# A change to a kernel

A Trainium2 kernel in raw Bass. Each change is traced through the code before it is run; then its result is given, and at the end why.

## The inputs

From the reference program:

~~~python
kernel_name = 'mk_decoder_preln_d1_seqx_r8_c6dde1'
~~~

The reference program's inputs, by name, type and shape:

~~~text
x: float32 [32, 64, 256]
ctx_1024: float32 [32, 64, 128]
fside_BxSx2_0: float32 [32, 64, 2]
L0_attn_Wq: float32 [256, 2048]
L0_attn_bq: float32 [2048]
L0_attn_Wk: float32 [256, 128]
L0_attn_bk: float32 [128]
L0_attn_Wv: float32 [256, 128]
L0_attn_bv: float32 [128]
L0_attn_Wo: float32 [2048, 256]
L0_attn_bo: float32 [256]
L0_xattn_Wq: float32 [256, 256]
L0_xattn_Wkv: float32 [128, 512]
L0_xattn_Wout: float32 [256, 256]
L0_xattn_bout: float32 [256]
L0_ffn_gate_w: float32 [16, 256]
L0_ffn_expert_up_w: float32 [16, 352, 256]
L0_ffn_expert_down_w: float32 [16, 256, 176]
L0_ffn_shared_up_w: float32 [704, 256]
L0_ffn_shared_down_w: float32 [256, 352]
~~~

## The kernel

This version passes the check below. Parts that the changes do not touch are left out, as marked.

~~~python
from contextlib import ExitStack
import concourse.bass as bass
from concourse import mybir
ALU = mybir.AluOpType
ACT = mybir.ActivationFunctionType
AX = mybir.AxisListType
F32 = mybir.dt.float32
BF16 = mybir.dt.bfloat16
I32 = mybir.dt.int32
U32 = mybir.dt.uint32
P = 128
D = 256
C2 = D // P
SEQ = 64
TOK = 2048
T = TOK // P
# ... lines 17 to 19 left out
INTER = 176
HALF_I = INTER // 2
SI = 352
SC = (SI + P - 1) // P
SIP = SC * P
# ... lines 25 to 27 left out
INLOOP = 10
# ... lines 29 to 42 left out
def decoder_kernel(nc, x, ctxT, pos, wk, wv, bk, bv, wo, bo, xwq, xwk, xwv, xwout, xbout, gate, upw, downw,
                   supw, sdownw, identity, identity_b, head_mask, inject_rows, before, rope_freq, region_base, iota_e,
                   token_ids, pad_rows, tile_ids, ones_f, ones_b, out):
    with ExitStack() as ctx:
        def sb(name, shape, dt=F32):
            return ctx.enter_context(nc.sbuf_tensor(name, shape, dt))
        def sem(name):
            return ctx.enter_context(nc.semaphore(name))
        routed = nc.dram_tensor("routed", [PAD_TILE + P, ROW], F32).ap()
        acc = [nc.dram_tensor(f"acc{k}", [ACC, D], F32).ap() for k in range(2)]
        scores = ctx.enter_context(nc.psum_tensor("scores", [P, 2048], F32))
        B4, B5, B6, B7 = (ctx.enter_context(nc.psum_tensor(f"bank{k}", [P, 512], F32)) for k in range(4, 8))
        SB = [scores[:, 512 * k:512 * k + 512] for k in range(4)]
        ident = sb("ident", [P, P])
# ... lines 57 to 69 left out
        wk_s = sb("wk_s", [P, C2, P])
        wv_s = sb("wv_s", [P, C2, P])
        bk_s = sb("bk_s", [P, 1])
        bv_s = sb("bv_s", [P, 1])
        wosum = sb("wosum", [P, D])
        bo_s = sb("bo_s", [P, D])
        xwq_s = sb("xwq_s", [P, C2, 2, D])
        xwk_s = sb("xwk_s", [P, 2, D])
        xwv_s = sb("xwv_s", [P, D])
        xwout_s = sb("xwout_s", [P, C2, D])
        xbout_s = sb("xbout_s", [P, D])
        gate_s = sb("gate_s", [P, C2, E])
        up_s = sb("up_s", [P, E, C2, 2 * INTER])
        down_s = sb("down_s", [HALF_I, E, 2, D])
        sup_s = sb("sup_s", [P, C2, 2, SIP])
        sdown_s = sb("sdown_s", [P, SC, D])
        xres = sb("xres", [P, T, D])
        xn3T_all = sb("xn3T_all", [P, T, D])
        cosT = sb("cosT", [P, TOK])
        sinT = sb("sinT", [P, TOK])
        prob = sb("prob", [P, 2048])
        probT = sb("probT", [P, 16, P])
        ctxK = sb("ctxK", [P, P])
        ctxV = sb("ctxV", [P, 2, 2, SEQ])
        st = [sb(f"st{k}", [P, 6]) for k in range(3)]
        ln = [(sb(f"mv{k}", [P, 2]), sb(f"lnv{k}", [P, 1]), sb(f"rs{k}", [P, 1]), sb(f"nt{k}", [P, 2]),
               sb(f"rstd{k}", [P, 1])) for k in range(3)]
        xn1 = sb("xn1", [P, D])
        xn1T = sb("xn1T", [P, D])
# ... lines 99 to 113 stand in the diff
        qr = sb("qr", [P, 2, P])
        qs = sb("qs", [P, 2, P])
        qT = sb("qT", [P, 2, P])
        kr = sb("kr", [P, 2, P])
        ks = sb("ks", [P, 2, P])
        kT = sb("kT", [P, 2, P])
        kblk = sb("kblk", [P, 2, 2, 4, SEQ])
        hmask4 = sb("hmask4", [P, 4])
        vblk = sb("vblk", [P, 2, 16, 32])
        onesblk = sb("onesblk", [P, 2, 32])
# ... lines 124 to 161 left out
        tail_f = sb("tail_f", [1, E])
        tail_i = sb("tail_i", [1, E], I32)
        fl1 = sb("fl1", [P, E + 1])
        ce = sb("ce", [P, E])
        cpad = sb("cpad", [P, E])
        cfl = sb("cfl", [P, E])
        nt = sb("nt", [P, 2 * E])
        tend = sb("tend", [P, 2 * E])
        past = sb("past", [P, 2 * E])
        jump = sb("jump", [P, 2 * E])
# ... lines 172 to 178 stand in the diff
        xgT = xn1T
        sil = xn1[:, 0:INTER]
        act_ = xn2[:, 0:INTER]
        aT = xn2T[0:HALF_I, :].rearrange("p (c q) -> p c q", c=2)
        spare = {(eng.engine, k): eng.alloc_register(f"count{k}")
                 for eng in (nc.vector, nc.gpsimd, nc.tensor) for k in range(2)}
        e_of = [nc.tensor.alloc_register(f"expert{k}") for k in range(4)]
        block = ctx.enter_context(nc.Block())
        S = {name: sem(name) for name in (
            "aT_ev aTp_done a_done acc_zeroed agg0 agg1 agg2 angle_step av_done bn0 bn1 bn2 c1_in "
# ... lines 189 to 199 stand in the diff
        S.update({f"xg_in{k}": sem(f"xg_in{k}") for k in range(RING)})
        S.update({f"added{k}": sem(f"added{k}") for k in range(2)})
        S.update({f"fin{q}_in{k}": sem(f"fin{q}_in{k}") for q in range(2) for k in range(4)})
        def tile_of(buf, t):
            return buf[:, bass.ds(t, 1), :].rearrange("p a d -> p (a d)")
        def hold(eng, count, k=0):
            if isinstance(count, int):
                return count
            eng.reg_add(spare[eng.engine, k], count, 0)
            return spare[eng.engine, k]
# ... lines 210 to 212 left out
        def fin_part(k, q):
            if q == EARLY:
                return xn3T_all[:, FT * k:FT * (k + 1), :]
            return (cosT, prob)[k // 2][:].rearrange("p (t d) -> p t d", d=D)[:, FT * (k % 2):FT * (k % 2) + FT, :]
        def wosum_half(eng, h, name):
            wob, other = prob[:], probT[:].rearrange("p c q -> p (c q)")
            o = 1024 * h
            eng.wait_ge(S["wo_in"], 32)
            eng.tensor_tensor(wob[:, o:o + 1024], wob[:, o:o + 1024], other[:, o:o + 1024], op=ALU.add).then_inc(S[name], 1)
            for k, w in enumerate((512, 256)):
                eng.wait_ge(S[name], k + 1)
                eng.tensor_tensor(wob[:, o:o + w], wob[:, o:o + w], wob[:, o + w:o + 2 * w], op=ALU.add).then_inc(S[name], 1)
        def first(t):
            return isinstance(t, int) and t == 0
# ... lines 227 to 245 left out
        def _(sp):
            sp.dma_start(ident[:], identity).then_inc(S["w1_in"], 16)
            sp.dma_start(xres[:, 0:2, :], x[0:2 * P, :].rearrange("(t p) d -> p t d", p=P)).then_inc(S["x0_in"], 16)
            sp.dma_start(wk_s[:], wk.rearrange("(c p) n -> p c n", p=P)).then_inc(S["w1_in"], 16)
            sp.dma_start(wv_s[:], wv.rearrange("(c p) n -> p c n", p=P)).then_inc(S["w1_in"], 16)
            sp.dma_start(bk_s[:], bk.rearrange("(p a) -> p a", a=1)).then_inc(S["w1_in"], 16)
            sp.dma_start(bv_s[:], bv.rearrange("(p a) -> p a", a=1)).then_inc(S["w1_in"], 16)
            sp.dma_start(bo_s[:], bo.partition_broadcast(P)).then_inc(S["w1_in"], 16)
            sp.dma_start(hmask[:], head_mask).then_inc(S["w1_in"], 16)
            sp.dma_start(xwk_in.rearrange("p (v n) -> p v n", v=2), xwk.rearrange("v p n -> p v n")).then_inc(S["w1_in"], 16)
            sp.dma_start(prob[:].rearrange("p (h n) -> p h n", n=D),
# ... lines 257 to 263 left out
            sp.dma_start(xres[:, 2:T, :], x[2 * P:TOK, :].rearrange("(t p) d -> p t d", p=P)).then_inc(S["c1_in"], 16)
# ... lines 265 to 297 left out
            sp.dma_start(routed[PAD_TILE:PAD_TILE + P, :], pad[:]).then_inc(S["pads_done"], 16)
            sp.wait_ge(S["tab_done"], 1)
# ... lines 300 to 303 left out
            sp.wait_ge(S["tail_done"], 1)
            for e in range(E):
                end = sp.value_load(tail_i[0:1, e:e + 1], min_val=e * REGION, max_val=e * REGION + TOK)
                sp.dma_start(routed[bass.ds(end, P), :], pad[:]).then_inc(S["pads_done"], 16)
            sp.wait_ge(S["pads_done"], 16 * (E + 1))
# ... lines 309 to 322 left out
            for k in range(4):
                sp.wait_ge(S["fin_add"], k + 1)
                sp.dma_start(out[FT * P * k:FT * P * (k + 1), :].rearrange("(t p) d -> p t d", p=P),
                             xres[:, FT * k:FT * (k + 1), :]).then_inc(S["out_done"], 16)
            sp.wait_ge(S["out_done"], 64)
        @block.gpsimd
        def _(pool):
            pool.memset(zeros[:], 0.0).then_inc(S["zero_set"], 1)
            pool.memset(p1[:], 0.0).then_inc(S["zero_set"], 1)
# ... lines 332 to 339 left out
                    o = 16 * half + 8 * hp
                    pool.memset(onesblk[64 * hp:64 * hp + 64, half, o:o + 8], 1.0).then_inc(S["vblk_set"], 1)
            pool.wait_ge(S["vblk_set"], 6)
            wosum_half(pool, 0, "wosumP_step")
            pool.wait_ge(S["w1_in"], 128)
            pool.tensor_tensor(hmask4[:], hmask[:, 0:4], hmask[:, 4:8], op=ALU.add).then_inc(S["hmask4_done"], 1)
            pool.wait_ge(S["hmask4_done"], 1)
            pool.wait_ge(S["x0_in"], 16)
            def next_xbo(t):
# ... lines 349 to 354 stand in the diff
                if live(3):
                    pool.wait_ge(S["xn3T_ev"], d + 1)
                    pool.tensor_copy(tile_of(xn3T_all, d), xn3T[:]).then_inc(S["xn3T_kept"], 1)
                    pool.wait_ge(S["xn3_done"], d + 1)
                    if not first(d):
                        pool.wait_ge(S["scattered"], d * 16 * TOPK)
                    pool.tensor_copy(xrow[:, 0:D], xn3[:]).then_inc(S["row_done"], 1)
                    pool.tensor_copy(xrow[:, D:D + 1].bitcast(I32), tokid[:, bass.ds(d, 1)]).then_inc(S["tok_done"], 1)
                if live(0):
                    pool.wait_ge(S["ks_done"], n + 1)
                    pool.tensor_tensor(kT[:], kr[:], ks[:], op=ALU.add).then_inc(S["kT_done"], 1)
                    pool.wait_ge(S["kT_done"], n + 1)
                    if not first(n):
                        pool.wait_ge(S["turned_done"], n)
                    pool.tensor_tensor(kblk[:].rearrange("p f b h k -> p (f b) h k"),
                                       kT[:].rearrange("p f (b k) -> p (f b) k", k=SEQ)[:, :, None, :].to_broadcast([P, 4, 4, SEQ]),
                                       hmask4[:, None, :, None].to_broadcast([P, 4, 4, SEQ]), op=ALU.mult).then_inc(S["kblk_done"], 1)
                if live(3):
                    pool.wait_ge(S["row_done"], d + 1)
                    pool.wait_ge(S["tok_done"], d + 1)
# ... lines 375 to 383 left out
                if live(1):
                    pool.wait_ge(S["x1_done"], b + 1)
# ... lines 386 to 389 left out
                    pool.tensor_tensor(xbout1[:], tile_of(xres, b), xbout_s[:], op=ALU.add).then_inc(S["xbout_done"], 1)
            loop1(pool, step)
            pool.wait_ge(S["acc_zeroed"], 32 * (ACC // P))
            def add(t, k, seen):
# ... lines 394 to 399 left out
                pool.indirect_dma_start(acc[k % 2], bass.IndirectOffsetOnAxis(ap=xg[k][:, D:D + 1].bitcast(I32), axis=0),
                                        y[k], None, compute_op=ALU.add).then_inc(S[f"added{k % 2}"], 16)
            for k in range(RING):
                add(k, k, None if k < 2 else 16 * (k // 2))
            with pool.Fori(1, RINGS - 1) as g:
                for k in range(RING):
                    add(g * RING + k, k, g * 16 * (RING // 2) + 16 * (k // 2))
            for k in range(LAST):
                g = RINGS - 1
                add(g * RING + k, k, g * 16 * (RING // 2) + 16 * (k // 2))
        @block.scalar
        def _(act):
            act.dma_start(freq[:], rope_freq).then_inc(S["pos_in"], 16)
            act.dma_start(posb, pos).then_inc(S["pos_in"], 16)
            act.preload_act_table_set("natural_log_exp_and_others")
            def rsqrt(k, t):
                mv, lnv, rs, _, _ = ln[k]
                act.wait_ge(S[LN[k]["agg"]], t + 1)
                act.activation(lnv[:], mv[:, 1:2], ACT.Ln, bias=EPS).then_inc(S[LN[k]["lnv"]], 1)
                act.wait_ge(S[LN[k]["lnv"]], t + 1)
                act.activation(rs[:], lnv[:], ACT.Exp, scale=-0.5).then_inc(S[LN[k]["rs0"]], 1)
# ... lines 421 to 431 stand in the diff
            for v in range(2):
                act.activation(xwk_s[:, v, :].rearrange("p (f r m) -> p f r m", f=2, m=32),
                               by_rows(xwk_in)[:, v, :, :, :], ACT.Copy).then_inc(S["xwk_set"], 1)
            next_qkv(0)
            def probabilities(t, h):
                act.wait_ge(S["inj_done"], 2 * t + 1 + h)
                if h == 0 and not first(t):
                    act.wait_ge(S["av_done"], t)
                if first(t):
                    act.wait_ge(S["wosum_done"], 1)
                act.activation(probT_flat[:, 1024 * h:1024 * h + 1024], scores[:, 1024 * h:1024 * h + 1024],
                               ACT.Exp, scale=XSCALE).then_inc(S["prob_done"], 1)
            def shared_silu(t):
# ... lines 445 to 447 left out
                act.activation(sg, SB[0][:, 0:SIP], ACT.Silu).then_inc(S["sg_done"], 1)
            def step(n, live):
                a, b, c, d = n, n - 1, n - 2, n - 3
                if live(2):
                    probabilities(c, 1)
                if live(1):
                    act.wait_ge(S["xn2Tp_done"], b + 1)
                    act.activation(xn2T[:], B6[:, 0:D], ACT.Copy).then_inc(S["xn2T_ev"], 1)
                if live(0):
                    for h in range(2):
                        r = slice(SEQ * h, SEQ * h + SEQ)
# ... lines 459 to 465 stand in the diff
                    act.wait_ge(S["lsh_done"], d + 1)
                    act.activation(lex[:], lsh[:], ACT.Exp, accum_out=lsum[:]).then_inc(S["lex_done"], 1)
                if more(n):
                    rsqrt(0, n + 1)
                if first(a):
                    act.wait_ge(S["xw_in"], 80)
                    for cv in range(4):
                        act.activation(xwq_s[:, cv // 2, cv % 2, :].rearrange("p (f r m) -> p f r m", f=2, m=32),
                                       by_rows(xwq_in)[:, cv, :, :, :], ACT.Copy).then_inc(S["xwq_set"], 1)
                if early(n) is not None:
                    act.preload_act_table_set("silu_and_others")
                    shared_silu(early(n))
                    act.preload_act_table_set("natural_log_exp_and_others")
                if first(a):
                    act.wait_ge(S["angle_step"], 6)
                    act.activation(sinT[:], angle, ACT.Sin, scale=freq[:, 1:2]).then_inc(S["table_step"], 1)
                if live(0):
                    act.wait_ge(S["p1Tp_done"], a + 1)
                    act.activation(p1T[:], B5[:, 0:P], ACT.Copy).then_inc(S["p1T_ev"], 1)
# ... lines 485 to 492 stand in the diff
                    act.preload_act_table_set("natural_log_exp_and_others")
                if drain(n, 2):
                    act.preload_act_table_set("silu_and_others")
                    shared_silu(INLOOP)
                if live(2):
                    act.wait_ge(S["av_done"], c + 1)
                    if not first(c):
                        act.wait_ge(S["o2T_ev"], c)
                    act.activation(lden[:], B4[:, D:2 * D], ACT.Ln).then_inc(S["lden_done"], 1)
# ... lines 502 to 512 left out
                if live(1):
# ... lines 514 to 516 left out
                    for hp in range(2):
                        r = slice(64 * hp, 64 * hp + 64)
                        act.activation(vblk[r, :, :, :].rearrange("p b c m -> p (b c m)")
                                       .rearrange("p (g a m) -> p g a m", a=4, m=16)[:, :, 0:4:3, 8 * hp:8 * hp + 8],
                                       B5[r, :].rearrange("p (g a h d) -> p g a h d", a=2, h=2, d=HD)[:, :, :, hp, :],
                                       ACT.Copy).then_inc(S["vblk_ev"], 1)
                if live(1):
                    act.wait_ge(S["mTp_done"], b + 1)
                    act.activation(mT[:], B6[:, 0:64].bitcast(BF16), ACT.Copy).then_inc(S["mT_ev"], 1)
# ... lines 526 to 534 left out
            def transposed(k, n):
                act.wait_ge(S["xTp_done"], n)
                act.activation(xgT[:], B4[:, 0:D], ACT.Copy).then_inc(S["xgT_ev"], 1)
            def routed_tile(t, k, more):
                act.wait_ge(S["up_done"], t + 1)
                act.activation(sil, SB[0][:, 0:INTER], ACT.Silu).then_inc(S["sil_done"], 1)
# ... lines 541 to 543 left out
                act.activation(aT.rearrange("p c q -> p (c q)"), SB[2][0:HALF_I, 0:2 * P], ACT.Copy).then_inc(S["aT_ev"], 1)
# ... lines 545 to 553 left out
        def _(dve):
# ... lines 555 to 557 left out
            def ln_stats(k, t):
                dve.bn_stats(st[k][:], tile_of(xres, t)).then_inc(S[LN[k]["bn"]], 1)
            def ln_step1(k, t):
                mv, _, rs, ntm, _ = ln[k]
                dve.wait_ge(S[LN[k]["rs0"]], t + 1)
                dve.tensor_scalar(ntm[:, 0:1], mv[:, 1:2], EPS, rs[:], ALU.add, ALU.mult).then_inc(S[LN[k]["nt"]], 1)
            def ln_step2(k, t):
                _, _, rs, ntm, _ = ln[k]
                dve.wait_ge(S[LN[k]["nt"]], 2 * t + 1)
                dve.tensor_scalar(ntm[:, 1:2], ntm[:, 0:1], rs[:], -0.5, ALU.mult, ALU.mult).then_inc(S[LN[k]["nt"]], 1)
            def ln_step3(k, t):
                _, _, rs, ntm, rstd = ln[k]
                dve.wait_ge(S[LN[k]["nt"]], 2 * t + 2)
                dve.tensor_scalar(rstd[:], ntm[:, 1:2], 1.5, rs[:], ALU.add, ALU.mult).then_inc(S[LN[k]["rstd"]], 1)
            def ln_step4(k, t, dst, name):
                mv, _, _, _, rstd = ln[k]
                dve.wait_ge(S[LN[k]["rstd"]], t + 1)
                dve.tensor_scalar(dst[:], tile_of(xres, t), mv[:, 0:1], rstd[:], ALU.subtract, ALU.mult).then_inc(S[name], 1)
# ... lines 576 to 583 left out
            dve.wait_ge(S["pos_in"], 32)
# ... lines 585 to 589 left out
            turn(dve.tensor_scalar(angle, posb, freq[:, 0:1], None, ALU.mult))
            turn(dve.tensor_scalar(cosT[:], angle, 1.0 / 6.283185307179586, ROUND, ALU.mult, ALU.add))
            turn(dve.tensor_scalar(cosT[:], cosT[:], ROUND, None, ALU.subtract))
            turn(dve.scalar_tensor_tensor(sinT[:], cosT[:], -TWO_PI_HI, angle, ALU.mult, ALU.add))
            turn(dve.scalar_tensor_tensor(angle, cosT[:], -TWO_PI_LO, sinT[:], ALU.mult, ALU.add))
# ... lines 595 to 597 left out
            def best_groups(d, t, with_ln):
# ... lines 599 to 603 left out
                dve.tensor_scalar(prb[:], lex[:], lrs[:], None, ALU.mult).then_inc(S["r_step"], 1)
# ... lines 605 to 619 left out
                dve.tensor_tensor(ghot[:], gidf[:, :, None].to_broadcast([P, TOPG, GROUPS]),
                                  iota[:, None, 0:GROUPS].to_broadcast([P, TOPG, GROUPS]), op=ALU.is_equal).then_inc(S["r_step"], 1)
                after(d, 7)
                dve.tensor_tensor(gm[:], ghot[:, 0, :], ghot[:, 1, :], op=ALU.add).then_inc(S["r_step"], 1)
                after(d, 8)
                dve.tensor_tensor(msc[:].rearrange("p (g e) -> p g e", g=GROUPS), prb[:].rearrange("p (g e) -> p g e", g=GROUPS),
                                  gm[:, :, None].to_broadcast([P, GROUPS, E // GROUPS]), op=ALU.mult).then_inc(S["r_step"], 1)
            def weigh_experts(d, c, with_ln):
# ... lines 628 to 632 left out
                dve.tensor_scalar(wsum1[:], wsum[:], 1e-20, None, ALU.add).then_inc(S["r_step"], 1)
                dve.wait_ge(S["eidf_done"], d + 1)
                dve.tensor_tensor(ehot[:], eidf[:, :, None].to_broadcast([P, TOPK, E]),
                                  iota[:, None, :].to_broadcast([P, TOPK, E]), op=ALU.is_equal).then_inc(S["r_step"], 1)
# ... lines 637 to 639 left out
                dve.tensor_reduce(self32[:], ehot[:].rearrange("p k e -> p e k"), AX.X, ALU.add).then_inc(S["r_step"], 1)
# ... lines 641 to 645 left out
                dve.tensor_tensor(msel[:], msc[:], self32[:], op=ALU.mult).then_inc(S["msel_done"], 1)
# ... lines 647 to 654 left out
                dve.tensor_scalar(xrow[:, D + 1:ROW], msel[:], wrec[:], None, ALU.mult).then_inc(S["cw_done"], 1)
            def slots_products(d):
                dve.wait_ge(S["slotE_done"], d + 1)
                dve.tensor_tensor(slot4[:], ehot[:], slotE[:, None, :].to_broadcast([P, TOPK, E]), op=ALU.mult) \
# ... lines 659 to 665 left out
            def shared_product(t):
# ... lines 667 to 670 left out
                dve.tensor_tensor(saT, sg, SB[1][:, 0:SIP], op=ALU.mult).then_inc(S["saT_done"], 1)
            def shared_sum(t):
                dve.wait_ge(S["sdn_done"], t + 1)
                dve.tensor_tensor(tile_of(xres, t), (B5 if t < INLOOP else SB[2])[:, 0:D], tile_of(xres, t), op=ALU.add).then_inc(S["xs_done"], 1)
            def step(n, live):
                a, b, c, d = n, n - 1, n - 2, n - 3
                if live(0):
                    dve.wait_ge(S["s1_done"], a + 1)
                    for h in range(2):
                        r = slice(SEQ * h, SEQ * h + SEQ)
                        dve.reduce_max(mx1[r, :], B5[r, r], AX.X).then_inc(S["mx1_done"], 1)
                if live(4):
                    slots_products(n - 4)
                if live(0):
                    dve.wait_ge(S["mx1_done"], 2 * a + 2)
                    dve.tensor_scalar(nmx1[:], mx1[:], -ASCALE, None, ALU.mult).then_inc(S["nmx1_done"], 1)
# ... lines 687 to 693 left out
                if live(3):
                    dve.wait_ge(S["lmx_done"], d + 1)
                    dve.tensor_scalar(lsh[:], B6[:, 0:E], lmx[:], None, ALU.subtract).then_inc(S["lsh_done"], 1)
                if live(4):
                    slots_whole(n - 4)
                if more(n):
                    if first(n - 1):
                        dve.wait_ge(S["c1_in"], 176)
                    ln_stats(0, n + 1)
# ... lines 703 to 711 stand in the diff
                    ln_step1(0, n + 1)
                    ln_step2(0, n + 1)
                    ln_step3(0, n + 1)
                    ln_step4(0, n + 1, xn1, "xn1_done")
                if live(1):
                    dve.wait_ge(S["q_done"], b + 1)
                    rope(B6, qr, qs, b, "qs_done")
                    dve.wait_ge(S["qs_done"], b + 1)
                    dve.tensor_tensor(qT[:], qr[:], qs[:], op=ALU.add).then_inc(S["qT_done"], 1)
                if early(n) is not None:
                    shared_product(early(n))
                if live(2):
# ... lines 724 to 727 left out
                    dve.tensor_tensor(lden[:], B4[:, D:2 * D], rden[:], op=ALU.mult).then_inc(S["newton_step"], 1)
                    dve.wait_ge(S["newton_step"], 2 * c + 1)
                    dve.scalar_tensor_tensor(lden[:], lden[:], -2.0, rden[:], ALU.add, ALU.mult).then_inc(S["newton_step"], 1)
                    dve.wait_ge(S["newton_step"], 2 * c + 2)
                    dve.scalar_tensor_tensor(o2T[:], B4[:, 0:D], -1.0, lden[:], ALU.mult, ALU.mult).then_inc(S["o2T_ev"], 1)
                if drain(n, 2):
                    shared_product(INLOOP)
                if first(a):
                    wosum_half(dve, 1, "wosumD_step")
# ... lines 737 to 746 stand in the diff
                    shared_sum(early(n))
                if live(1):
                    maxima(b, 1)
                if live(2):
                    dve.wait_ge(S["wout_done"], c + 1)
                    dve.wait_ge(S["xbout_done"], c + 1)
                    dve.tensor_tensor(tile_of(xres, c), B6[:, 0:D], xbout1[:], op=ALU.add).then_inc(S["x2_done"], 1)
                if live(1):
                    dve.wait_ge(S["max_done"], 2 * b + 2)
                    dve.tensor_scalar(mstack[:, :, 0:8], mS[:], -1.0, None, ALU.mult).then_inc(S["mhi_done"], 1)
# ... lines 757 to 759 left out
                if live(1):
                    dve.wait_ge(S["mhi_done"], b + 1)
                    dve.scalar_tensor_tensor(mstack[:, :, 8:16], mS[:], -1.0, mstack[:, :, 0:8], ALU.mult, ALU.subtract) \
# ... lines 763 to 765 left out
                if live(0):
                    dve.wait_ge(S["x1_done"], a + 1)
# ... lines 768 to 789 left out
                if live(0):
                    ln_step1(1, a)
                    dve.wait_ge(S["kp_done"], a + 1)
                    if first(a):
                        dve.wait_ge(S["table_step"], 3)
# ... lines 795 to 797 left out
                    rope(B7, kr, ks, a, "ks_done")
# ... lines 799 to 807 left out
                if live(3):
                    dve.wait_ge(S["pre_done"], d + 1)
                    dve.tensor_tensor(slotE[:], B7[:, 0:E], base_e[:], op=ALU.add).then_inc(S["slotE_done"], 1)
                    if d < T - 1:
                        dve.tensor_tensor(macc[:], macc[:], sel[:], op=ALU.add).then_inc(S["macc_done"], 1)
# ... lines 813 to 818 left out
            def rope(bank, r, s_, t, s_name):
                both = bank[:].rearrange("p (f v q) -> p f v q", f=2, v=2)
                tab = lambda x: x[:, None, bass.ds(t * P, P)].to_broadcast([P, 2, P])
                dve.tensor_tensor(r[:], both[:, :, 0, :], tab(cosT), op=ALU.mult)
                dve.tensor_tensor(s_[:], both[:, :, 1, :], tab(sinT), op=ALU.mult).then_inc(S[s_name], 1)
# ... lines 824 to 834 left out
            then(dve.tensor_copy(cnt[:], B7[:, E:2 * E]))
            dve.tensor_scalar(cfl[:], cnt[:], 1.0 / P, -(P - 1.0) / (2 * P), ALU.mult, ALU.add)
            then(dve.tensor_scalar(cpad[:], cnt[:], 1.0 / P, (P - 1.0) / (2 * P), ALU.mult, ALU.add))
            dve.tensor_scalar(cfl[:], cfl[:], ROUND, None, ALU.add)
            then(dve.tensor_scalar(cpad[:], cpad[:], ROUND, None, ALU.add))
# ... lines 840 to 844 left out
            dve.tensor_scalar(jump[:, 0:E], fl1[:, 0:E], -1.0, float(REGION // P), ALU.mult, ALU.add)
            then(dve.tensor_tensor_scan(tend[:], onesf[:], nt[:], 0.0, ALU.mult, ALU.add))
            dve.scalar_tensor_tensor(jump[:, E:2 * E], fl1[:, 1:E + 1], float(REGION // P), ce[:], ALU.add, ALU.subtract)
            then(dve.tensor_scalar(past[:], tend[:], tileid[:], None, ALU.is_le))
            dve.scalar_tensor_tensor(jump[:, E - 1:E], fl1[:, 0:1], -float(E * REGION // P), jump[:, E - 1:E], ALU.add, ALU.add)
            then(dve.reduce_sum(tcols[:, 2:3], past[:], AX.X))
            dve.tensor_scalar(tcols[:, 1:2], tcols[:, 2:3], float(E), -float(E), ALU.is_ge, ALU.mult)
            then(dve.tensor_tensor(rowt[:], past[:], jump[:], op=ALU.mult))
            dve.tensor_tensor(tcols[:, 1:2], tcols[:, 2:3], tcols[:, 1:2], op=ALU.add)
            then(dve.reduce_sum(tcols[:, 3:4], rowt[:], AX.X))
            dve.tensor_scalar(tcols[:, 1:2], tcols[:, 1:2], E - 1.0, None, ALU.min)
            then(dve.tensor_scalar(tcols[:, 0:1], tcols[:, 3:4], tileid[:], float(P), ALU.add, ALU.mult))
            dve.tensor_scalar(tcols[:, 0:1], tcols[:, 0:1], float(PAD_TILE), None, ALU.min).then_inc(S["tcols_done"], 1)
            shared_product(T - 2)
            dve.wait_ge(S["tabTp_done"], 1)
            dve.tensor_copy(tabT[:].rearrange("a b t -> a (b t)"), B5[0:1, 0:2 * P]).then_inc(S["tab_done"], 1)
            shared_sum(T - 3)
            then(dve.tensor_tensor(tail_f[:], cnt[0:1, :], base_e[0:1, :], op=ALU.add))
            dve.tensor_copy(tail_i[:], tail_f[:]).then_inc(S["tail_done"], 1)
# ... lines 864 to 866 left out
            dve.wait_ge(S["tab_done"], 1)
            def gated(t):
                dve.wait_ge(S["sil_done"], t + 1)
                dve.tensor_tensor(act_, sil, SB[0][:, INTER:2 * INTER], op=ALU.mult).then_inc(S["a_done"], 1)
            def weighted(t, k):
                dve.wait_ge(S["dn_done"], t + 1)
                e = dve.value_load(tabT[0:1, 1, bass.ds(t, 1)], min_val=0, max_val=E - 1)
                dve.tensor_scalar(y[k], SB[1][:, 0:D], xg[k][:, bass.ds(e + (D + 1), 1)], None, ALU.mult).then_inc(S["y_done"], 1)
# ... lines 875 to 886 left out
            for q, name in ((EARLY, "fin_step"), (LATE, "fin_add")):
                for k in range(4):
# ... lines 889 to 891 left out
                    part = xres[:, FT * k:FT * (k + 1), :]
                    dve.tensor_tensor(part, part, fin_part(k, q), op=ALU.add).then_inc(S[name], 1)
        @block.tensor
        def _(pe):
            pe.wait_ge(S["w1_in"], 128)
            def transpose2(bank, src):
                for h in range(2):
                    last = pe.transpose(bank[:, h * P:h * P + P], src[:, h * P:h * P + P], ident[:])
                return last
            def av(f):
                for s_ in range(2):
                    q = slice(SEQ * s_, SEQ * s_ + SEQ)
                    for o, weights in ((0, lambda cc: vblk[:, s_, cc, :]), (D, lambda cc: onesblk[:, cc % 2, :])):
                        o += P * f + SEQ * s_
                        for half in range(2):
                            for j in range(4):
                                cc = 8 * f + 2 * j + half
                                last = pe.matmul(B4[32 * j:32 * j + 32, o:o + SEQ], weights(cc), probT[:, cc, q],
                                                 start=half == 0, stop=half == 1)
                return last
            def turned_scores_of():
                for f in range(2):
                    for j in range(2):
                        for s_ in range(2):
                            q = slice(SEQ * s_, SEQ * s_ + SEQ)
                            for r_ in range(4):
                                g = slice(32 * r_, 32 * r_ + 32)
                                o = D * f + P * j + SEQ * s_
                                last = pe.matmul(SB[r_][:, o:o + SEQ],
                                                 kblk[g, f, s_, 2 * j:2 * j + 2, :].rearrange("p h k -> p (h k)"), qT[g, f, q],
                                                 start=f == 0 and j == 0 and s_ == 0, stop=False, skip_group_check=True)
                return last
            def less_maxima(half):
                for o in range(0, 512, P):
                    for r_ in (2 * half, 2 * half + 1):
                        g = slice(32 * r_, 32 * r_ + 32)
                        last = pe.matmul(SB[r_][:, o:o + P], inj[g, o:o + P], mT[g, :], start=False, stop=True,
                                         skip_group_check=True)
                return last
            def next_xn1T(t):
                pe.wait_ge(S["xn1_done"], t + 1)
                transpose2(B4, xn1).then_inc(S["xn1Tp_done"], 1)
            def scores_of():
                for f in range(2):
                    for s_ in range(2):
                        q = slice(SEQ * s_, SEQ * s_ + SEQ)
                        for r_ in range(4):
                            g = slice(32 * r_, 32 * r_ + 32)
                            last = pe.matmul(SB[r_][q, D * f:D * f + D], qT[g, f, q],
# ... lines 941 to 954 stand in the diff
                    if not first(t):
                        pe.wait_ge(S[("sg_done", "saT_done")[v]], t)
                    for j in range(SC):
                        for h in range(C2):
                            last = pe.matmul(SB[v][:, j * P:j * P + P], sup_s[:, h, v, j * P:j * P + P],
                                             xn3T_all[:, bass.ds(t, 1), h * P:h * P + P].rearrange("p a q -> p (a q)"),
                                             start=h == 0, stop=h == 1)
                    last.then_inc(S[name], 1)
            def shared_down(t):
                pe.wait_ge(S["saT_done"], t + 1)
                if not first(t):
                    pe.wait_ge(S["xs_done"], t)
                for j in range(SC):
                    last = pe.matmul((B5 if t < INLOOP else SB[2])[:, 0:D], saT[:, j * P:j * P + P], sdown_s[:, j, :], start=j == 0, stop=j == SC - 1)
                last.then_inc(S["sdn_done"], 1)
            def step(n, live):
                a, b, c, d = n, n - 1, n - 2, n - 3
                if live(0):
                    pe.wait_ge(S["kT1_ev"], a + 1)
                    pe.wait_ge(S["vT1_ev"], a + 1)
# ... lines 975 to 981 stand in the diff
                    for h in range(C2):
                        last = pe.matmul(B6[:, 0:E], xn3T[:, h * P:h * P + P], gate_s[:, h, :], start=h == 0, stop=h == 1)
                    last.then_inc(S["gate_done"], 1)
                if live(1):
                    if first(b):
                        pe.wait_ge(S["xw_in"], 80)
                        pe.wait_ge(S["c1_in"], 176)
                    pe.wait_ge(S["xn2_done"], b + 1)
                    if live(3):
                        pe.wait_ge(S["lsh_done"], d + 1)
                    elif not first(b):
                        pe.wait_ge(S["mT_ev"], b)
                    transpose2(B6, xn2).then_inc(S["xn2Tp_done"], 1)
                if live(2):
# ... lines 996 to 1002 stand in the diff
                if drain(n, 2):
                    shared_up(INLOOP)
                if early(n) is not None:
                    if first(early(n)):
                        pe.wait_ge(S["sw_in"], 32)
                    pe.wait_ge(S["prob_done"], 2 * c + 1)
                    shared_up(early(n))
                if live(1):
                    pe.wait_ge(S["xn2T_ev"], b + 1)
                    if first(b):
                        pe.wait_ge(S["xwq_set"], 4)
                    for f in range(2):
                        for v in range(2):
                            o = (2 * f + v) * P
                            for h in range(C2):
                                last = pe.matmul(B6[:, o:o + P], xwq_s[:, h, v, f * P:f * P + P], xn2T[:, h * P:h * P + P],
# ... lines 1019 to 1041 stand in the diff
                    if not first(b):
                        pe.wait_ge(S["prob_done"], 2 * b)
                    if early(n) is not None:
# ... lines 1045 to 1051 stand in the diff
                if drain(n, 2):
                    shared_up(INLOOP + 1)
                    shared_down(INLOOP)
                if live(2):
                    pe.wait_ge(S["o2T_ev"], c + 1)
                    if live(1):
                        pe.wait_ge(S["qs_done"], b + 1)
                    else:
                        pe.wait_ge(S["lsh_done"], d + 1)
                    for h in range(C2):
                        last = pe.matmul(B6[:, 0:D], o2T[:, h * P:h * P + P], xwout_s[:, h, :], start=h == 0, stop=h == 1)
                    last.then_inc(S["wout_done"], 1)
                if more(n):
# ... lines 1065 to 1071 stand in the diff
                    if early(n) is not None:
                        pe.wait_ge(S["xs_done"], early(n) + 1)
                    if live(2):
                        pe.wait_ge(S["av_done"], c + 1)
                    for s_ in range(2):
                        last = pe.matmul(B5[:, D * s_:D * s_ + D], ctxV[:, s_, :, :].rearrange("c h k -> c (h k)"),
                                         xwv_s[:], start=True, stop=True)
                    last.then_inc(S["v_done"], 1)
                if live(0):
                    pe.wait_ge(S["ctxK_in"], 16 * (a + 1))
                    pe.wait_ge(S["x1_done"], a + 1)
                    if first(a):
                        pe.wait_ge(S["xwk_set"], 2)
                    for f in range(2):
                        for v in range(2):
                            o = (2 * f + v) * P
                            last = pe.matmul(B7[:, o:o + P], xwk_s[:, v, f * P:f * P + P], ctxK[:], start=True, stop=True)
                    last.then_inc(S["kp_done"], 1)
                if live(1):
                    pe.wait_ge(S["max_done"], 2 * b + 2)
                    turned_scores_of().then_inc(S["turned_done"], 1)
# ... lines 1093 to 1113 left out
                if live(3):
# ... lines 1115 to 1118 left out
                    pe.matmul(B7[:, 0:E], tri[:], sel[:], start=True, stop=False)
                    last = pe.matmul(B7[:, 0:E], ones[:], macc[:], start=False, stop=True)
                    if d == T - 1:
                        pe.matmul(B7[:, E:2 * E], ones[:], sel[:], start=True, stop=False)
                        last = pe.matmul(B7[:, E:2 * E], ones[:], macc[:], start=False, stop=True)
                    last.then_inc(S["pre_done"], 1)
# ... lines 1125 to 1130 left out
            pe.wait_ge(S["tcols_done"], 1)
            pe.matmul(B5[0:1, 0:P], tcols[:, 0:1], ident[:], start=True, stop=True)
            pe.matmul(B5[0:1, P:2 * P], tcols[:, 1:2], ident[:], start=True, stop=True).then_inc(S["tabTp_done"], 1)
# ... lines 1134 to 1137 left out
            pe.wait_ge(S["tab_done"], 1)
# ... lines 1139 to 1141 left out
            def rows_in(t, k, g):
                pe.wait_ge(S[f"xg_in{k}"], (g + 1) * 16)
                transpose2(B4, xg[k]).then_inc(S["xTp_done"], 1)
            def up(t, e):
                pe.wait_ge(S["xgT_ev"], t + 1)
                for h in range(C2):
                    last = pe.matmul(SB[0][:, 0:2 * INTER], xgT[:, h * P:h * P + P],
                                     up_s[:, bass.ds(e, 1), h, :].rearrange("p a n -> p (a n)"), start=h == 0, stop=h == 1)
                last.then_inc(S["up_done"], 1)
            def down(t, e):
# ... lines 1152 to 1154 left out
                for h in range(2):
                    last = pe.matmul(SB[1][:, 0:D], aT[:, h, :], down_s[:, bass.ds(e, 1), h, :].rearrange("p a n -> p (a n)"),
                                     start=h == 0, stop=h == 1)
                last.then_inc(S["dn_done"], 1)
            def gated_T(t):
                pe.wait_ge(S["a_done"], t + 1)
                for h in range(2):
                    last = pe.transpose(SB[2][0:HALF_I, h * P:h * P + P], act_[:, h * HALF_I:h * HALF_I + HALF_I], ident[:])
                last.then_inc(S["aTp_done"], 1)
# ... lines 1164 to 1186 left out
def kernel(**inputs):
# ... lines 1188 to 1197 left out
    sup = np.zeros((D, 2, SIP), f)
    sup[:, :, :SI] = a["L0_ffn_shared_up_w"].T.reshape(D, 2, SI)
    sdown = np.zeros((SIP, D), f)
# ... lines 1201 to 1206 left out
    arrays = {
# ... lines 1208 to 1212 left out
        "xwq": swapped(a["L0_xattn_Wq"]).reshape(2, C2, P, D).transpose(2, 1, 0, 3),
        "xwk": swapped(wkv[:, :D]), "xwv": wkv[:, D:], "xwout": a["L0_xattn_Wout"], "xbout": a["L0_xattn_bout"], "gate": a["L0_ffn_gate_w"].T,
        "upw": a["L0_ffn_expert_up_w"].reshape(E, 2 * INTER, C2, P).transpose(3, 0, 2, 1),
        "downw": a["L0_ffn_expert_down_w"].reshape(E, D, 2, HALF_I).transpose(3, 0, 2, 1),
        "supw": sup.reshape(C2, P, 2, SIP).transpose(1, 0, 2, 3),
# ... lines 1218 to 1243 left out
~~~

## The check

Each version is built for the chip and then run in the instruction-level simulator with its race detector on. The run must end, and the outputs must be finite and agree with the reference within bounds. A version can fail by a data race, a semaphore race, a deadlock, NaN or inf, wrong values, a read of memory that it has not written, or a refusal by the build. The simulator fills memory that was never written with NaN and refuses most reads of bytes that still belong to an earlier tile. The race detector takes semaphore waits and drains, with what follows from them, as order. Queue order serves between TensorE's matmuls and transposes, except in the row-tile case below; on another engine it does not order a compute instruction's write after an earlier compute instruction's read, whatever the distance. It also counts as data races, when nothing orders them, two engines on one PSUM bank and 32-partition quadrant, reads included; two matmuls from different row tiles of one tiling mode into one bank and quadrant; and two Pool instructions in which different Q7 cores both read or both write the same 16 partitions, the cores being counted from each operand's start partition. A wait on an engine's compute instruction covers its earlier compute instructions. Most reads of SBUF or PSUM bytes last written under another tensor's name are refused, padding included.

## Change 1, to the kernel above

~~~diff
--- before.py
+++ after.py
@@ -99,15 +99,15 @@
         xbo = sb("xbo", [P, D])
         kT1 = sb("kT1", [P, P])
         vT1 = sb("vT1", [P, P])
-        v1 = sb("v1", [P, P])
+        u1 = sb("u1", [P, D])
+        wvT = sb("wvT", [P, D])
+        wu_s = sb("wu_s", [P, C2, D])
         mx1 = sb("mx1", [P, 1])
         nmx1 = sb("nmx1", [P, 1])
         p1 = sb("p1", [P, P])
-        p1n = sb("p1n", [P, P])
         sum1 = sb("sum1", [P, 1])
         rsum1 = sb("rsum1", [P, 1])
         p1T = sb("p1T", [P, P])
-        oT1 = sb("oT1", [P, P])
         xn2 = sb("xn2", [P, D])
         xn2T = sb("xn2T", [P, D])
         xbout1 = sb("xbout1", [P, D])
@@ -172,7 +172,7 @@
         rowt = sb("rowt", [P, 2 * E])
         tcols = sb("tcols", [P, 4])
         tabT = sb("tabT", [1, 2, P], I32)
-        sg, saT = sb("sg", [P, SIP])[:], sb("saT", [P, SIP])[:]
+        sg, saT = prob[:, 0:SIP], prob[:, SIP:2 * SIP]
         y = [cosT[:, D * k:D * k + D] for k in range(RING)]
         probT_flat = probT[:].rearrange("p c q -> p (c q)")
         xg = [(sinT, probT_flat)[k % 2][:, ROW * (k // 2):ROW * (k // 2) + ROW] for k in range(RING)]
@@ -189,11 +189,11 @@
             "ctxK_in ctxV_in cw_done dn_done eidf_done eidx_done fin_add fin_step gate_done hmask4_done inj_done kT1_ev "
             "kT_done kblk_done kp_done ks_done lex_done lmx_done lnv0 lnv1 lnv2 lsh_done mT_ev mTp_done lden_done newton_step "
             "macc_done max_done mhi_done mlo_done msel_done mx1_done nmx1_done nt0 nt1 nt2 o2T_ev "
-            "oT1_done oT1_ev out_done p1T_ev p1Tp_done p1_done p1n_done pads_done pos_in pr1_done "
+            "out_done p1T_ev p1Tp_done p1_done u_done u_ev fold_step bo2_done pads_done pos_in pr1_done "
             "pre_done prob_done qT_done q_done qkv1_done qs_done r_step rden_done row_done rs00 rs01 rs02 "
             "rstd0 rstd1 rstd2 rsum1_done rw_in s1_done s_done saT_done scattered sdn_done sel_done sg_done "
             "sil_done slot4_done slotE_done slotf_done slots_done supg_done supu_done sw_in t_step "
-            "tabTp_done tab_done tail_done table_step tcols_done tok_done turned_done up_done v1_ev vT1_ev "
+            "tabTp_done tab_done tail_done table_step tcols_done tok_done turned_done up_done vT1_ev "
             "v_done vblk_ev vblk_set w1_in wo_in wosumD_step wosumP_step wosum_done wout_done wrec_done "
             "ws_step x0_in x1_done x2_done xTp_done xbo_done xbout_done xgT_ev xn1T_ev xn1Tp_done xn1_done "
             "xn2T_ev xn2Tp_done xn2_done xn3T_ev xn3T_kept xn3Tp_done xn3_done xs_done xw_in xwk_set xwq_set y_done zero_set ").split()}
@@ -349,6 +349,7 @@
                 if not first(t):
                     pool.wait_ge(S["x1_done"], t)
                 pool.tensor_tensor(xbo[:], tile_of(xres, t), bo_s[:], op=ALU.add).then_inc(S["xbo_done"], 1)
+            pool.wait_ge(S["bo2_done"], 1)
             next_xbo(0)
             def step(n, live):
                 a, b, c, d = n, n - 1, n - 2, n - 3
@@ -421,11 +422,18 @@
             def next_xn1T(t):
                 act.wait_ge(S["xn1Tp_done"], t + 1)
                 act.activation(xn1T[:], B4[:, 0:D], ACT.Copy).then_inc(S["xn1T_ev"], 1)
+            def next_u(t):
+                act.wait_ge(S["u_done"], t + 1)
+                act.activation(u1[:], B4[:, D:2 * D], ACT.Copy).then_inc(S["u_ev"], 1)
             def next_qkv(t):
                 act.wait_ge(S["qkv1_done"], t + 1)
                 act.activation(kT1[:], B4[:, 0:P], ACT.Identity, bias=bk_s[:]).then_inc(S["kT1_ev"], 1)
                 act.activation(vT1[:], B4[:, P:2 * P], ACT.Identity, bias=bv_s[:]).then_inc(S["vT1_ev"], 1)
-                act.activation(v1[:], B4[:, 2 * P:3 * P], ACT.Copy).then_inc(S["v1_ev"], 1)
+                if first(t):
+                    act.wait_ge(S["fold_step"], 1)
+                    act.activation(wvT[:], SB[2][:, 0:D], ACT.Copy).then_inc(S["fold_step"], 1)
+                else:
+                    next_u(t)
             rsqrt(0, 0)
             next_xn1T(0)
             act.wait_ge(S["w1_in"], 128)
@@ -459,7 +467,8 @@
                         if h == 0:
                             act.wait_ge(S["nmx1_done"], a + 1)
                             if not first(a):
-                                act.wait_ge(S["p1n_done"], a)
+                                act.wait_ge(S["rsum1_done"], a)
+                                act.wait_ge(S["p1Tp_done"], a)
                         act.activation(p1[r, r], B5[r, r], ACT.Exp, bias=nmx1[r, :], scale=ASCALE,
                                        accum_out=sum1[r, :]).then_inc(S["p1_done"], 1)
                 if live(3):
@@ -485,8 +494,10 @@
                 if first(a):
                     act.activation(posb, angle, ACT.Abs).then_inc(S["table_step"], 1)
                 if live(0):
-                    act.wait_ge(S["oT1_done"], a + 1)
-                    act.activation(oT1[:], B5[:, 0:P], ACT.Identity, bias=bv_s[:]).then_inc(S["oT1_ev"], 1)
+                    if first(a):
+                        act.wait_ge(S["fold_step"], 3)
+                        act.activation(wu_s[:].rearrange("p c n -> p (c n)"), SB[0][:], ACT.Copy).then_inc(S["fold_step"], 1)
+                        next_u(0)
                 if first(a):
                     act.wait_ge(S["table_step"], 2)
                     act.activation(cosT[:], posb, ACT.Sin, scale=-1.0, bias=1.5707963267948966).then_inc(S["table_step"], 1)
@@ -703,9 +714,9 @@
                     ln_aggregate(0, n + 1)
                 if live(0):
                     dve.wait_ge(S["p1_done"], 2 * a + 2)
+                    if not first(a):
+                        dve.wait_ge(S["x1_done"], a)
                     dve.reciprocal(rsum1[:], sum1[:]).then_inc(S["rsum1_done"], 1)
-                    dve.wait_ge(S["rsum1_done"], a + 1)
-                    dve.tensor_scalar(p1n[:], p1[:], rsum1[:], None, ALU.mult).then_inc(S["p1n_done"], 1)
                 if live(3):
                     best_groups(d, n + 1, more(n))
                 elif more(n):
@@ -737,10 +748,14 @@
                     dve.wait_ge(S["wosumD_step"], 3)
                     dve.wait_ge(S["wosumP_step"], 3)
                     dve.tensor_tensor(wosum[:], prob[:, 0:D], prob[:, 1024:1024 + D], op=ALU.add).then_inc(S["wosum_done"], 1)
+                    dve.wait_ge(S["fold_step"], 3)
+                    dve.tensor_tensor(bo_s[:], SB[1][:, 0:D], bo_s[:], op=ALU.add).then_inc(S["bo2_done"], 1)
                 if live(0):
                     dve.wait_ge(S["pr1_done"], a + 1)
                     dve.wait_ge(S["xbo_done"], a + 1)
-                    dve.tensor_tensor(tile_of(xres, a), B7[:, 0:D], xbo[:], op=ALU.add).then_inc(S["x1_done"], 1)
+                    dve.wait_ge(S["rsum1_done"], a + 1)
+                    dve.scalar_tensor_tensor(tile_of(xres, a), B7[:, 0:D], rsum1[:], xbo[:], ALU.mult, ALU.add) \
+                        .then_inc(S["x1_done"], 1)
                 if live(1):
                     maxima(b, 0)
                 if early(n) is not None:
@@ -941,14 +956,28 @@
                                              kblk[g, f, s_, :, :].rearrange("p h k -> p (h k)"),
                                              start=f == 0, stop=f == 1, skip_group_check=True)
                 return last
+            def next_u(t):
+                for h in range(C2):
+                    last = pe.matmul(B4[:, D:2 * D], xn1T[:, h * P:h * P + P], wu_s[:, h, :], start=h == 0, stop=h == 1)
+                last.then_inc(S["u_done"], 1)
+            def first_u():
+                pe.wait_ge(S["fold_step"], 2)
+                pe.wait_ge(S["wosum_done"], 1)
+                for h in range(C2):
+                    pe.matmul(SB[0][:, D * h:D * h + D], wvT[:, h * P:h * P + P], wosum[:], start=True, stop=True)
+                pe.matmul(SB[1][:, 0:D], bv_s[:].to_broadcast([P, P]), wosum[:], start=True, stop=True).then_inc(S["fold_step"], 1)
+                pe.wait_ge(S["fold_step"], 4)
+                next_u(0)
             def next_qkv(t):
                 pe.wait_ge(S["xn1T_ev"], t + 1)
                 for i, w in enumerate((wk_s, wv_s)):
                     for h in range(C2):
-                        pe.matmul(B4[:, i * P:i * P + P], w[:, h, :], xn1T[:, h * P:h * P + P], start=h == 0, stop=h == 1)
-                for h in range(C2):
-                    last = pe.matmul(B4[:, 2 * P:3 * P], xn1T[:, h * P:h * P + P], wv_s[:, h, :], start=h == 0, stop=h == 1)
+                        last = pe.matmul(B4[:, i * P:i * P + P], w[:, h, :], xn1T[:, h * P:h * P + P], start=h == 0, stop=h == 1)
                 last.then_inc(S["qkv1_done"], 1)
+                if first(t):
+                    transpose2(SB[2], wv_s[:].rearrange("p c n -> p (c n)")).then_inc(S["fold_step"], 1)
+                else:
+                    next_u(t)
             def shared_up(t):
                 pe.wait_ge(S["xn3T_kept"], t + 1)
                 for v, name in ((0, "supg_done"), (1, "supu_done")):
@@ -975,7 +1004,7 @@
                     if live(2):
                         pe.wait_ge(S["vblk_ev"], 2 * b)
                     elif not first(a):
-                        pe.wait_ge(S["oT1_ev"], a)
+                        pe.wait_ge(S["p1T_ev"], a)
                     pe.matmul(B5[:, 0:P], vT1[:], kT1[:], start=True, stop=True).then_inc(S["s1_done"], 1)
                 if live(3):
                     pe.wait_ge(S["xn3T_ev"], d + 1)
@@ -996,7 +1025,7 @@
                     pe.wait_ge(S["prob_done"], 2 * c + 1)
                     pe.wait_ge(S["vblk_ev"], 2 * c + 2)
                     if live(0):
-                        pe.wait_ge(S["v1_ev"], a + 1)
+                        pe.wait_ge(S["u_ev"], a + 1)
                     else:
                         pe.wait_ge(S["o2T_ev"], c)
                     av(0)
@@ -1019,23 +1048,22 @@
                                                  start=h == 0, stop=h == 1)
                     last.then_inc(S["q_done"], 1)
                 if live(0):
-                    pe.wait_ge(S["p1n_done"], a + 1)
-                    pe.transpose(B5[:, 0:P], p1n[:], ident[:]).then_inc(S["p1Tp_done"], 1)
+                    pe.wait_ge(S["p1_done"], 2 * a + 2)
+                    pe.wait_ge(S["mx1_done"], 2 * a + 2)
+                    pe.transpose(B5[:, 0:P], p1[:], ident[:]).then_inc(S["p1Tp_done"], 1)
                 if live(2):
                     pe.wait_ge(S["prob_done"], 2 * c + 2)
                     av(1).then_inc(S["av_done"], 1)
                 if live(0):
+                    if first(a):
+                        first_u()
                     pe.wait_ge(S["p1T_ev"], a + 1)
-                    pe.matmul(B5[:, 0:P], v1[:], p1T[:], start=True, stop=True).then_inc(S["oT1_done"], 1)
-                if live(0):
-                    pe.wait_ge(S["oT1_ev"], a + 1)
+                    pe.wait_ge(S["u_ev"], a + 1)
                     if live(1):
                         pe.wait_ge(S["ks_done"], a)
                     if live(3) and not first(d):
                         pe.wait_ge(S["slotE_done"], d)
-                    if first(a):
-                        pe.wait_ge(S["wosum_done"], 1)
-                    pe.matmul(B7[:, 0:D], oT1[:], wosum[:], start=True, stop=True).then_inc(S["pr1_done"], 1)
+                    pe.matmul(B7[:, 0:D], p1T[:], u1[:], start=True, stop=True).then_inc(S["pr1_done"], 1)
                 if live(1):
                     pe.wait_ge(S["qT_done"], b + 1)
                     pe.wait_ge(S["kblk_done"], b + 1)
@@ -1045,7 +1073,7 @@
                         pe.wait_ge(S["saT_done"], early(n) + 1)
                     scores_of().then_inc(S["s_done"], 1)
                 if early(n) is not None:
-                    pe.wait_ge(S["oT1_ev"], min(n + 1, T))
+                    pe.wait_ge(S["p1T_ev"], min(n + 1, T))
                     if not live(0):
                         pe.wait_ge(S["vblk_ev"], 2 * b)
                     shared_down(early(n))
@@ -1065,7 +1093,7 @@
                     if live(2):
                         pe.wait_ge(S["o2T_ev"], c + 1)
                     else:
-                        pe.wait_ge(S["v1_ev"], a + 1)
+                        pe.wait_ge(S["u_ev"], a + 1)
                     next_xn1T(a + 1)
                 if live(1):
                     pe.wait_ge(S["ctxV_in"], 32 * (b + 1))
~~~

### Trace

1. The hunks, in order.
- Buffers: `v1`, `p1n` and `oT1` go; `u1`, `wvT` (1 KiB per partition each) and `wu_s` (2 KiB) come.
- `sg` and `saT` become `prob[:, 0:384]` and `prob[:, 384:768]`.
- Semaphores: `u_done u_ev fold_step bo2_done` replace `oT1_*`, `p1n_done`, `v1_ev`.
- Pool: `bo2_done` is waited before `next_xbo(0)`.
- ACT: `next_u` reads `B4[:, D:2 * D]`; `next_qkv` copies `wvT` from SB[2] on the first tile; the `p1` guard changes; `wu_s` is copied from SB[0].
- DVE: `p1n` goes; `rsum1` gains a wait; `bo_s` is rewritten from SB[1]; x1 becomes a `scalar_tensor_tensor`.
- PE: `next_u`, `first_u`, a shorter `next_qkv`, a `p1` transpose, one `p1T`/`u1` matmul into B7, and several wait names.

2. Space. Added: 1 + 1 + 2 KiB. Removed: `v1`, `p1n`, `oT1` at 0.5 KiB each, and `sg`, `saT` at 1.5 KiB each. The sum falls by 0.5 KiB.

3. Is the algebra the same? `transpose2(SB[2], wv_s...)` gives `wvT[n, hP+p] = wv[hP+p, n]`. With `wosum` as the moving operand, SB[0][:, D*h:] holds `(wv wosum)[hP+p, d]`, which is `wu_s[p, h, d]`. `u1 = xn1 wu` follows with K over the two halves. The old path was `(P_norm v + bv) wosum + bo + x`. The new one is `rsum1 * (p1 u1) + x + (bo + bv wosum)`. The broadcast stationary `bv_s` puts `bv wosum` on all 128 rows. Row scaling by `rsum1` commutes with the right product. The values agree.

4. Do two engines sharing `fold_step` make a semaphore race? PE takes it to 1 at the transpose; ACT waits 1 and makes 2; PE waits 2 and makes 3; ACT waits 3 and makes 4; PE waits 4. Each increment is ordered behind the one before, and the DVE wait for 3 can only be met by the PE matmul. That closes.

5. Can the new Pool wait deadlock? Pool stops at `bo2_done` after `wosum_half(pool, 0, ...)` and the `hmask4` work. DVE reaches the `bo_s` add after `wosumP_step` 3, which Pool has already given, and after `fold_step` 3. PE gives 3 in `first_u`, behind `p1_done` 2, `mx1_done` 2, `p1Tp_done` and `wosum_done`; DVE sets the last one just before its own wait. ACT's waits up to there are `nmx1_done`, `agg0`, `xw_in`, `angle_step` and `p1Tp_done`; none printed depends on Pool's xbo. No cycle is seen.

6. `sg` and `saT` in `prob`: can they overwrite the `wo` sum? ACT waits `wosum_done` in `probabilities` at the first tile, and the first early silu follows that on its queue; `wosumP_step` 3 precedes `wosum_done`, covering Pool's reads. The `saT` product is a DVE instruction behind `supu`/`sg` completions that follow from the same point. The late `fin` loads reuse `prob`; their waits are among lines left out, but the accumulations they need follow routed PE work issued after the last `shared_down`. The name is still `prob` throughout.

7. The fold's banks in the first trip. SB[2], SB[0] and SB[1] are used before any score exists. ACT's SB[2] read ends with `fold_step` 2, its SB[0] read with 4, both waited by PE. DVE's SB[1] read precedes `qT_done` 1 on the DVE queue, and `scores_of` waits `qT_done`. These close.

8. `p1`, `p1T`, `u1`, `rsum1` reuse. ACT's new `exp` waits `rsum1_done >= a` (sum1 read) and `p1Tp_done >= a` (p1 read). `p1T` is rewritten after the next `p1Tp_done`, a PE instruction later than the B7 matmul that read it; `u1` is rewritten after the next `u_done`, likewise later. `rsum1` is rewritten after `x1_done >= a`. All ordered.

9. Now B4 in `next_qkv`. The old code put `qkv1_done` on the last of all B4 writes, columns 0 to 383, so ACT read a quiet bank. The new code has
`last = pe.matmul(B4[:, i * P:i * P + P], w[:, h, :], ...)`, `last.then_inc(S["qkv1_done"], 1)`, then for t >= 1 `next_u(t)`, whose body is two `pe.matmul(B4[:, D:2 * D], ...)` with no wait in it.
At t = 0 the next PE work is the transpose into SB[2], another bank, so the first trip is clean. `first_u` writes B4 only after `fold_step` 4, which ACT issues after its `kT1` and `vT1` copies; a wait on an engine's compute instruction covers its earlier compute instructions.

10. At t = 1: PE's fourth matmul completes and `qkv1_done` becomes 2. ACT passes `act.wait_ge(S["qkv1_done"], t + 1)` and reads `B4[:, 0:P]` into `kT1`, then `B4[:, P:2 * P]` into `vT1`. Meanwhile PE issues the two `next_u(1)` matmuls. Does disjointness of columns help? `bank4` is [P, 512] fp32, 2048 bytes, exactly one bank; columns 0 to 255 and 256 to 511 share it on all four quadrants. The Trainium skill's PSUM page says a TensorE write and a ScalarE read in one bank and quadrant collide even at disjoint columns, and that the guard must be by bank and quadrant.

11. Is there some other edge between ACT's reads and `next_u(1)`? ACT's `kT1_ev` 2 and `vT1_ev` 2 are waited by PE only at the start of the next step, after `next_u` in the queue. `u_done` orders ACT's later `u1` copy after PE, not PE after the `kT1` copy. Nothing in `next_u` or between the increment and the matmuls waits on ACT. The pair is unordered, and the same holds for every t from 1 to 15. The lines left out around the call cannot add a wait inside the printed helper.

12. B4 before `next_xn1T`: PE waits `u_ev` there, or `o2T_ev` with `u_ev` already waited for `av(0)`. That part holds, so the defect is confined to the split of `qkv1_done` from the remaining B4 writes.

13. Weighing: values, fold order and buffer reuse hold up. The ACT copies of `kT1`/`vT1` against PE's `next_u(t)` matmuls in bank 4 are unordered from tile 1 on every schedule, so the forecast is a data race, reported as a PSUM bank conflict, before any wrong value matters.

Verdict before the run: it fails with a data race (chance of passing: 5 in 100).

### Result

The version failed with a data race.

~~~text
PsumBankConflict: PSUM bank conflict (core 0): Activation READ(bank4) and the earlier PE WRITE(bank4) both use PSUM bank 4, partitions 0-31, and nothing orders them: the earlier instruction is PE instruction #28 and engine Activation is only synchronized with PE instructions through #26.
Prior Instruction I-5409 :  PE Matmult out=[dt.float32@bank4_set+256:[[512, 128], [1, 256]]] in=[dt.float32@wu_s_set+256:[[512, 128], [1, 256]], dt.float32@xn1T_set+128:[[256, 128], [1, 128]]] start_tensor_calc=False stop_tensor_calc=True tile_size=(128, 128) tile_position=(0, 0)  update:S[u_done]++1
Current Instruction I-1652 : ACT Activation wait:S[qkv1_done]>=2 out=[dt.float32@kT1_set:[[128, 128], [1, 128]]] in=[dt.float32@bank4_set:[[512, 128], [1, 128]], dt.float32@bk_s_set:[[1, 128], [1, 1]], 1, 0] func=ActivationFunctionType.Identity  update:S[kT1_ev]++1
~~~

## Trying a fix

Steps 9 to 11 found this fault. Activation's `kT1` read carries `qkv1_done` >= 2, which covers PE only through #26; PE #28, the second `next_u(1)` matmul, writes `bank4` unordered with it. Moving `next_u(t)` ahead of the key and value matmuls puts it under `qkv1_done` without a new wait.

~~~diff
--- before.py
+++ after.py
@@ -971,4 +971,6 @@
             def next_qkv(t):
                 pe.wait_ge(S["xn1T_ev"], t + 1)
+                if not first(t):
+                    next_u(t)
                 for i, w in enumerate((wk_s, wv_s)):
                     for h in range(C2):
@@ -977,6 +979,4 @@
                 if first(t):
                     transpose2(SB[2], wv_s[:].rearrange("p c n -> p (c n)")).then_inc(S["fold_step"], 1)
-                else:
-                    next_u(t)
             def shared_up(t):
                 pe.wait_ge(S["xn3T_kept"], t + 1)
~~~

From tile 1 on, `qkv1_done` now follows all six B4 matmuls, so ACT reads a quiet bank until PE waits for `u_ev`. Each accumulation group still closes before the next starts, and columns 256 to 511 keep their data. No wait, count or byte of space is added, so no new deadlock arises. The remaining risk is a fault the early stop hid, such as the late reuse of `prob` in left-out lines. Chance of passing: 85 in 100.

The patched version passed the check.

The run confirms that the moved `next_u(t)` closes the conflict, and no second fault showed; the patched version was not run on a chip. The patch cures the fault and keeps the whole change. It gives up the overlap of the two `B4[:, D:2 * D]` matmuls with the `kT1` and `vT1` copies, which the change had opened. The doubt about the late reuse of `prob` did not come true in the simulator.

## Why change 1 failed

The rule that decides is on the Trainium skill's PSUM page: a TensorE write and a ScalarE read in one bank and quadrant collide even at disjoint columns. A chip is therefore exposed too; not run there. In the kernel before the change, `qkv1_done` sat on the last of all B4 matmuls in `next_qkv`, so ScalarE's copies began only once that bank was quiet.

The trace in hindsight. Steps 9 to 11 decided it. Step 5 has one false statement: "ACT's waits up to there are `nmx1_done`, `agg0`, `xw_in`, `angle_step` and `p1Tp_done`". The printed code also has ScalarE wait for `xn1Tp_done`, `w1_in`, `qkv1_done`, `fold_step` at 1 and the `lnv0` count; the step's conclusion stands. Step 6 rested on left-out lines for the `fin` loads and for when `early` begins. The patched version passed with the `prob` reuse, the Pool wait and the fold unchanged, which settles those doubts for the simulator only.

To carry over. When the matmuls that fill one PSUM bank are split and the completion increment stays on an earlier one, check that no later matmul into that bank and the same 32-partition quadrant can run while another engine, released by that increment, accesses any columns of them.
